# A change to a kernel

A Trainium2 kernel in raw Bass. Each change is traced through the code before it is run; then its result is given, and at the end why.

## The inputs

From the reference program:

~~~python
kernel_name = 'mk_seq_postln_d1_jaxref_r8_d91f28'
~~~

The reference program's inputs, by name, type and shape:

~~~text
L0_attn_x: float32 [8, 512, 256]
L0_attn_w_qkv: float32 [256, 768]
L0_attn_w_out: float32 [256, 256]
L0_ffn_gate_w: float32 [16, 256]
L0_ffn_gate_b: float32 [16]
L0_ffn_w1: float32 [16, 176, 256]
L0_ffn_b1: float32 [16, 176]
L0_ffn_w2: float32 [16, 256, 176]
L0_ffn_b2: float32 [16, 256]
L0_ffn_w3: float32 [16, 176, 256]
L0_ffn_b3: float32 [16, 176]
L0_ffn_ws1: float32 [352, 256]
L0_ffn_bs1: float32 [352]
L0_ffn_ws2: float32 [256, 352]
L0_ffn_bs2: float32 [256]
L0_ffn_ws3: float32 [352, 256]
L0_ffn_bs3: float32 [352]
~~~

## The kernel

This version passes the check below. Parts that the changes do not touch are left out, as marked.

~~~python
from contextlib import ExitStack
import numpy as np
import concourse.bass as bass
from concourse import mybir
P = 128
B, S, D = 8, 512, 256
HEADS, HD = 16, 16
E, H, HS, TOP_K = 16, 176, 352, 6
KD = D // P
QT = S // P
GH = 4
NG = HEADS // GH
# ... lines 13 to 17 left out
FILLS = 11
T_ALL = B * S
PAY = 276
ID_COL = D + E
CAP = T_ALL + P
UNUSED_ROW = E * CAP
PAD_RUNS = 16
BLOCKS = 207
UNROLL = 8
LAST_BLOCKS = BLOCKS % UNROLL
HK = H // 2
UP, W2_AT = 2 * H, 4 * H
W_COLS = W2_AT + 2 * D
W_E = 2 * W_COLS
BIAS_AT, BIAS_K, DOWN_K = 96, 98, 100
ST = 3
HALF = 2
HT_TOK = HALF * P
HALVES = T_ALL // HT_TOK
HC1 = 10
T1 = ST * HC1
T_SH = ST * HALVES
# ... lines 40 to 48 left out
ST_BANKS, SM_BANKS = 2, 3
assert SF % ST_BANKS == 0
# ... lines 51 to 109 left out
SCATTERS_LAST.update({(3, 0): 1, (3, 1): 1, (3, 2): 2, (3, 3): 1, (3, 4): 2})
RANK_AT = (0, 0)
ROWS_TILE = 1
FIRST_W_AT = {(0, 4): 0, (1, 0): 1, (1, 4): 2, (2, 0): 3, (2, 6): 4, (3, 2): 5}
EPILOGUE_AT = {2: ("t0", "t1"), 4: ("p0", "p1"), 7: ("x0", "x1"), 9: ("r",), 12: ("d",)}
NORMALIZE_TILE, SOFTMAX_TILE, STORE_X1_TILE, RANK_TILE = 5, 10, 9, 12
SCATTERS_UP_TO_INVERSE = 9
TABLE_TILES = (13, 14, 16)
W_ITEMS = ST + E
W_ORDER = (0, 1, 14, 2, 3, 4, 5, 6, 7, 8, 9, 10, 11, 12, 13, 15)
W_ITEM_AT = {2: 6, 4: 7, 6: 8, 9: 9, 12: 10, 15: 11, 18: 12, 21: 13, 24: 14}
W_LOAD_AT = {15: 12, 18: 13, 21: 14}
PACED_FROM, TILES_TO_SCATTERS = 9, (2, 3)
PADS_FROM, TILES_TO_PADS = 13, (3, 4)
W_FRONT, W_ON_SP = max(W_ITEM_AT.values()) + 1, min(W_LOAD_AT.values())
LATE_W = W_ITEMS - W_FRONT
LATE_TURNS = 2
LATE_W_AT = {3: ((0, 0),), 4: ((0, 1),), 7: ((1, 0),), 8: ((1, 1),), 11: ((2, 0),), 12: ((2, 1),), 15: ((3, 0), (3, 1))}
LATE_LOAD_AT = {5: 0, 8: 1, 12: 2, 15: 3}
LATE_CHECK = 4
assert all((e - (E - TOP_K)) * T_ALL >= P * UNROLL * (LATE_TURNS + 1) for e in W_ORDER[W_FRONT - ST:])
AFTER_SCORES, AFTER_ATTEND, AFTER_ROUTER, AFTER_RANK, AFTER_TABLES, AFTER_SCATTER = 2, 5, 9, 12, 13, 15
# ... lines 132 to 141 stand in the diff
def fills_of(g, s):
    done = sum(FILLS_OF_SUB[g][:s])
    return tuple(range(done, done + FILLS_OF_SUB[g][s]))
def key_of(stage, g=None):
    return [k for k in MISC if MISC[k] == stage and g in (None, k[0])][0]
def has(b, g, stage):
    first, last = isinstance(b, int) and b == 0, isinstance(b, int) and b == B - 1
    if first and stage in BATCH_BEFORE:
        return False
    return not (last and (stage in NEXT_BATCH or (stage == "m" and g == NG - 1)))
MISC_FIRST = [k for k in MISC if has(0, k[0], MISC[k])]
def fill_of(n, b=1):
    return n % 2, (b - 1) * (len(MISC) // 2) + (n + 1) // 2
def fill_no(b, key):
    if isinstance(b, int) and b == 0:
        return fill_of(len(PROLOGUE) + MISC_FIRST.index(key) + 1)
    keys = list(MISC)
    if isinstance(b, int) and b == B - 1:
        keys = [k for k in keys if has(b, k[0], MISC[k])]
    return fill_of(len(PROLOGUE) + len(MISC_FIRST) + keys.index(key) + 1, b)
FILLS_BEFORE_EPILOGUE = (
    len(PROLOGUE) + len(MISC_FIRST) + (B - 2) * len(MISC) + len([k for k in MISC if has(B - 1, k[0], MISC[k])])
)
assert len(MISC) % 2 == 0
def epilogue_fill(stage):
    return fill_of(FILLS_BEFORE_EPILOGUE + EPILOGUE.index(stage) + 1)
def postln_layer(nc, xT, x, wqk, wv, wo, gw, gb, ws, we, b13, b2s, out):
# ... lines 169 to 176 left out
    def sb(name, shape, dt=fp32, where=ctx):
        return where.enter_context(nc.sbuf_tensor(name, shape, dt))
    def sa(name, shape, dt=fp32):
        return sb(name, shape, dt, phase_a)
    with ctx:
        x1_d = nc.dram_tensor("x1_d", (T_ALL + P, D), fp32).ap()
        z_d = nc.dram_tensor("z_d", (T_ALL + P, D), fp32).ap()
# ... lines 184 to 243 left out
        before = sa("before", [P, P], bf16)
# ... lines 245 to 264 left out
        x1p = [sa(f"x1p{n}", [P, QT, PAY]) for n in range(2)]
        index = [sa(f"index{n}", [P, QT * TOP_K], u32) for n in range(2)]
        raw0 = probs[0][:].rearrange("p h t -> p (h t)")
        wqk_raw, wv_raw, wo_raw = raw0[:, 0:1024], raw0[:, 1024:1536], raw0[:, 1536:2048]
        phase_a.close()
        w_raw = [sb(f"w_raw{n}", [P, W_COLS], where=phase_w) for n in range(2)]
        phase_w.close()
        xb_hi = [sb(f"xb_hi{n}", [P, KD, P], f32r) for n in range(2)]
        xb_lo = [sb(f"xb_lo{n}", [P, KD, P], f32r) for n in range(2)]
        hb = [sb(f"hb{n}", [P, H]) for n in range(2)]
        hb_hi = [sb(f"hb_hi{n}", [P, KD, P], f32r) for n in range(2)]
        hb_lo = [sb(f"hb_lo{n}", [P, KD, P], f32r) for n in range(2)]
        sb("raw_end", [P, 2 * W_COLS - 4 * KD * P * 2 - 2 * H])
        late_raw = sb("late_raw", [P, W_COLS], where=phase_l)
        phase_l.close()
        hidden = [sb(f"hidden{n}", [P, HT_TOK]) for n in range(2)]
        h_hi = [sb(f"h_hi{n}", [P, HT_TOK], f32r) for n in range(2)]
        h_lo = [sb(f"h_lo{n}", [P, HT_TOK], f32r) for n in range(2)]
        X1T = [sb(f"x1T_{n}", [P, 2, KD, HT_TOK], f32r) for n in range(2)]
        w_shared = sb("ws_hi_lo", [P, ST, 2, 6, P], f32r)
        W = [w_shared[:, :, n] for n in range(2)]
        z_sb = [sb(f"z_sb{n}", [P, HALF, D], where=phase_z) for n in range(2)]
        x1T_raw = [sb(f"x1T_raw{n}", [P, KD, HT_TOK], where=phase_z) for n in range(2)]
        phase_z.close()
        y_sb = [sb(f"y_sb{n}", [P, D]) for n in range(4)]
        xb = [sb(f"xb{n}", [P, PAY]) for n in range(4)]
# ... lines 291 to 297 stand in the diff
        fin_mv = sb("fin_mv", [P, HALVES, HALF, 2])
        fin_var = sb("fin_var", [P, HALVES, HALF])
# ... lines 300 to 305 stand in the diff
        ov = psum[:, 6, :]
        shared = [psum[:, n, :] for n in (3, 7)]
        shared_late = [psum[:, n, :] for n in (6, 7)]
        PROLOGUE_BANKS = [psum[:, n, :] for n in (2, 0, 1, 3, 6, 7)]
        uv_ps = [psum[:, n, :] for n in range(2)]
        y_ps = [psum[:, 4 + n, :] for n in range(2)]
        xt_ps = [psum[:, n, :] for n in (2, 6)]
        ht_ps = [psum[:, n, :] for n in (3, 7)]
        tables_ps = psum[:, 3, :]
        wqk_loaded = sem("wqk_loaded")
        w_loaded = sem("w_loaded")
        gw_loaded = sem("gw_loaded")
        xT_loaded = sem("xT_loaded")
        xres_loaded = sem("xres_loaded")
        cleared = sem("cleared")
        ones_set = sem("ones_set")
        consts = sem("consts")
        warm_set = sem("warm_set")
        w_hi_done = sem("w_hi_done")
        w_lo_done = sem("w_lo_done")
        xT_hi_done = sem("xT_hi_done")
        xT_lo_done = sem("xT_lo_done")
# ... lines 328 to 374 left out
        late_w_lo = sem("late_w_lo")
        x1T_hi_done = sem("x1T_hi_done")
        x1T_lo_done = sem("x1T_lo_done")
        late_loaded = [sem(f"late_loaded{n}") for n in range(len(x1T_late))]
# ... lines 379 to 402 left out
        fin_loaded = [sem(f"fin_loaded{n}") for n in range(HALVES)]
# ... lines 404 to 410 left out
        fin_half_done = sem("fin_half_done")
        out_stored = sem("out_stored")
        block = ctx.enter_context(nc.Block())
        PARTS3 = ((0, 0), (0, 1), (1, 0))
        LAST = B - 1
        STEPS_R = 11
        STORED = 32
        SCATTERS = QT * TOP_K
        TABLE_STEPS = 11
        SUM_BANKS = 6
        RANKED = 3
        def x1T_of(hc):
            return x1T_d[hc // 2, :, :, hc % 2 * HT_TOK:hc % 2 * HT_TOK + HT_TOK]
        def raw_x1T(hc):
            if hc == HC1 + 1:
                return X1T[hc % 2][:, 1].bitcast(fp32), x1T_loaded[hc % 2], 16 * (hc // 2 + 1)
            if hc < HC1 + 1:
                return x1T_raw[hc % 2], x1T_loaded[hc % 2], 16 * (hc // 2 + 1)
            return x1T_late[hc - HC1 - 2], late_loaded[hc - HC1 - 2], 16
        def rows_of(flat, hc):
            rows = flat[hc * HT_TOK:hc * HT_TOK + HT_TOK]
# ... lines 432 to 442 stand in the diff
        def tokens_of(rows, t):
            return rows[t * S:t * S + S].rearrange("(q p) d -> p q d", p=P)
        def settle(eng, passed):
            eng.sem_inc(passed, 1)
        def moved(j0, k):
            return j0 + (k // UNROLL) * UNROLL, k % UNROLL
        def by_blocks(eng, body):
            for turn in range(LATE_TURNS):
                body(UNROLL * turn, turn == 0, False)
            with eng.Fori(0, BLOCKS // UNROLL - LATE_TURNS) as turn:
                body(UNROLL * turn + LATE_TURNS * UNROLL, False, False)
            body(BLOCKS - LAST_BLOCKS, False, True)
        def blocks_of(last):
            return LAST_BLOCKS if last else UNROLL
        def bank_of(T):
            return (T + T1 + (T >= T1)) % 2
        def sum_of(hc):
            if hc < HC1:
                return y_ps[(hc + HC1) % 2]
            return (y_ps[::-1] + xt_ps + ht_ps)[(hc - HC1) % SUM_BANKS]
        @block.sync
        def _(sp):
# ... lines 465 to 492 left out
            def iteration(b, par):
                last = isinstance(b, int) and b == LAST
                first = isinstance(b, int) and b == 0
# ... lines 496 to 525 left out
            def store_x1(t, tp):
                sp.wait_ge(t_lo_done, 4 * t + 4)
                sp.dma_start(tokens_of(x1_d, t), x1p[tp][:, :, 0:D]).then_inc(x1_stored, 16)
# ... lines 529 to 536 left out
            def load_x1T(hc):
                buf, loaded, _ = raw_x1T(hc)
                sp.wait_ge(x1_stored, STORED * (hc // 2 + 2))
                sp.dma_start(buf[:], x1T_of(hc)).then_inc(loaded, 16)
            def load_first_chunk():
# ... lines 542 to 548 left out
                for hc in range(2):
                    load_x1T(hc)
# ... lines 551 to 570 left out
                store_pads()
            def load_late_w(m):
                if m == 0:
                    sp.wait_ge(down_done, T1)
                else:
                    sp.wait_ge(late_w_lo, 2 * m)
                sp.dma_start(late_raw[:], we[W_ORDER[W_FRONT - ST + m]]).then_inc(late_w_loaded, 16)
            def load_blocks(j0, first, last):
                rows = []
                for q in range(0, UNROLL, 4):
                    rows += nc.values_load_multi_w_load_instructions(
                        table[0:1, bass.ds(j0 + q, 4)], engines=[mybir.EngineType.SP], min_val=0,
                        max_val=UNUSED_ROW, skip_runtime_bounds_check_because="clamped to the unused row")[1]
                if first:
                    sp.wait_ge(pad_stored, 16 * (E + 1))
                    for n in range(2):
                        sp.wait_ge(scattered[n], 16 * SCATTERS * (B // 2))
                    sp.wait_ge(x1T_lo_done, HC1 + 1)
                for k in range(blocks_of(last)):
                    if not (first and k < 4):
                        sp.wait_ge(xt_full, j0 + (k - 3))
                        sp.wait_ge(xb_used, j0 + (k - 3))
# ... lines 593 to 600 stand in the diff
                i = FINAL_ORDER[m]
                sp.wait_ge(fin_done, m + 1)
                if m >= NORMALIZED_BY_ACT:
                    sp.wait_ge(fin_half_done, m - NORMALIZED_BY_ACT + 1)
                sp.dma_start(rows_of(out, i), fin_x[i][:]).then_inc(out_stored, 16)
            table = tables[:].rearrange("o q j -> o (q j)")
            sp.sem_inc(x1_stored, STORED)
            sp.dma_start(bias[:], b13).then_inc(small_loaded, 16)
            sp.dma_start(b2_rows[:], b2s).then_inc(small_loaded, 16)
            load_stack(0, 0, 0)
            sp.wait_ge(xT_lo_done, 1)
            sp.dma_start(xT_raw[:], xT[1]).then_inc(xT_loaded, 16)
            load_stack(0, 0, 1)
            load_shift(0, 0, 0, 0)
            sp.wait_ge(small_loaded, 32)
            late = T_ALL + P - HC1 * HT_TOK
            sp.dma_start(z_d[HC1 * HT_TOK:T_ALL + P].rearrange("(q p) d -> p q d", p=P),
                         b2_rows[:].unsqueeze(1).to_broadcast([P, late // P, D])).then_inc(z_set, 16)
            sp.dma_start(x1_d[T_ALL:T_ALL + P], b2_rows[:]).then_inc(z_set, 16)
            sp.wait_ge(cleared, CLEARED)
            sp.wait_ge(consts, CONSTS)
            sp.dma_start(xs_d[UNUSED_ROW:UNUSED_ROW + P, :], pad_block[:]).then_inc(pad_stored, 16)
            sp.dma_start(pads_d, pad_block[:]).then_inc(pads_set, 16)
            for b in range(B):
                iteration(b, b % 2)
            shared_tiles()
            sp.wait_ge(tables_loaded, 64)
            by_blocks(sp, load_blocks)
            for n, src, dst in ((1, z_d, fin_z), (0, x1_d, fin_x)):
                sp.wait_ge(added[n], 16 * ((BLOCKS + 1 - n) // 2))
                for i in FINAL_ORDER[:FINAL_FIRST]:
                    load_final(i, src, dst)
            for i in FINAL_ORDER[FINAL_FIRST:]:
                load_final(i, x1_d, fin_x)
                load_final(i, z_d, fin_z)
            for m in range(HALVES):
                store_final(m)
            sp.wait_ge(out_stored, 16 * HALVES)
        @block.tensor
        def _(pe):
            def fill(no, banks=shared):
                bank, count = no
                pe.wait_ge(misc_free[bank], count - 1)
                return banks[bank], misc_full[bank]
            def three_pass(dst, lhs, rhs):
                n = 0
                for k in range(KD):
                    for a, b in PARTS3:
                        last = nc.tensor.matmul(dst, lhs(a, k), rhs(b, k), start=n == 0, stop=n == 3 * KD - 1)
                        n += 1
                return last
            def scores_for_max(G, par, g, f):
                n = FILLS * G + f
                bank = n % SM_BANKS
                if n >= SM_BANKS:
                    pe.wait_ge(sm_free, n - (SM_BANKS - 1))
                qt, heads = SCORE_FILLS[f]
# ... lines 658 to 665 left out
            def scores(G, par, g, s):
                for f in PROB_FILLS_OF_SUB[s]:
                    kt, heads = PROB_FILLS[f]
                    n = SF * G + f
                    if not (isinstance(n, int) and n < ST_BANKS):
# ... lines 671 to 679 left out
            def attend(G, par, g, kt):
                if kt == 0 and not (isinstance(G, int) and G == 0):
# ... lines 682 to 708 left out
            def transpose_rows(misc, full, src, k):
                for qt in range(QT):
                    last = nc.tensor.transpose(misc[:, qt * P:qt * P + P], src[:, qt, k * P:k * P + P], ident[:])
# ... lines 712 to 742 left out
            def misc_stage(b, g, stage, bank, tp=0):
                misc, full = bank
                if stage in QK:
                    project_qk(misc, full, b + 1, QK.index(stage))
# ... lines 747 to 756 left out
                elif stage[0] == "x":
                    if stage == "x0":
                        pe.wait_ge(x1_done, 2 * b)
                    transpose_rows(misc, full, x1p[tp], int(stage[1]))
# ... lines 761 to 764 left out
            def iteration(b, par):
                whole = isinstance(b, int)
# ... lines 767 to 809 left out
                        for bank in range(2):
                            pe.wait_ge(misc_free[bank], 3)
                        transpose_max(*fill(fill_of(len(PROLOGUE))), 0, 0)
            pe.wait_ge(ones_set, 2)
            pe.wait_ge(w_lo_done, 4)
            for b in range(B):
                iteration(b, b % 2)
            def epilogue(t):
                if t == 0:
                    for kt in (1, 2, 3):
                        attend(NG * B - 1, LAST % 2, NG - 1, kt)
                if t == ROWS_TILE:
                    transpose_out(NG * B - 1)
                for stage in EPILOGUE_AT.get(t, ()):
                    misc_stage(B, 0, stage, fill(epilogue_fill(stage), shared_late), LAST % 2)
            def shared_up(T):
                t, hc, n = T % ST, T // ST, bank_of(T)
                if T < ST:
                    pe.wait_ge(wt_lo, t + 1)
                if t == 0:
                    pe.wait_ge(x1T_lo_done, hc + 1)
                if T in (T1, T1 + 1):
# ... lines 832 to 838 stand in the diff
                last.then_inc(uv_tile_full, 1)
            def shared_down(T):
                t, hc, n = T % ST, T // ST, bank_of(T)
                pe.wait_ge(h_lo_done, T + 1)
                if t == 0 and hc in (HC1, HC1 + 1):
                    pe.wait_ge(y_out, BLOCKS - 1 + hc - HC1)
                elif t == 0 and 2 <= hc < HC1:
                    pe.wait_ge(z_done, hc - 1)
                elif t == 0 and hc >= HC1 + SUM_BANKS:
                    pe.wait_ge(z_done, hc - SUM_BANKS + 1)
                for j in range(HALF):
                    for m, (a, b) in enumerate(PARTS3):
                        last = nc.tensor.matmul(
                            sum_of(hc)[:, j * D:j * D + D], (h_hi, h_lo)[a][n][:, j * P:j * P + P],
                            W[b][:, t, 4:6, :].rearrange("p d n -> p (d n)"),
                            start=t == 0 and j == 0 and m == 0, stop=t == ST - 1 and m == 2, skip_group_check=True)
                last.then_inc(down_done, 1)
            def block_tables():
                pe.wait_ge(table_step, TABLE_STEPS)
                nc.tensor.transpose(tables_ps[0:4, 0:P], of_block[:], ident[:])
                for q in range(2):
                    last = nc.tensor.matmul(tables_ps[:, P + q * P:2 * P + q * P],
# ... lines 861 to 867 left out
            def block_up(j0, k, at, first):
# ... lines 869 to 871 left out
                else:
                    pe.wait_ge(hidden_done, T1 - 1 + k)
                pe.wait_ge(x_lo_done, j0 + (k + 1))
                nc.tensor.matmul(uv, select[0:BIAS_K, :], w_flat[0:BIAS_K, bass.ds(at + W_COLS + W2_AT, UP)],
                                 start=True, stop=False)
                for d in range(KD):
                    for a, b in PARTS3:
                        last = nc.tensor.matmul(uv, (xb_hi, xb_lo)[a][k % 2][:, d, :],
                                                w_flat[:, bass.ds(at + b * W_COLS + d * UP, UP)], start=False,
# ... lines 881 to 890 left out
            def block_down(j0, k, at, early):
# ... lines 892 to 894 left out
                else:
                    pe.wait_ge(z_done, HC1 - 1 + k)
                    pe.wait_ge(hb_ones, 2)
                y = y_ps[k % 2][:, 0:D]
                for d in range(KD):
                    for a, b in PARTS3:
                        rows = DOWN_K if (d, a, b) == (KD - 1, 0, 1) else HK
                        last = nc.tensor.matmul(y, (hb_hi, hb_lo)[a][k % 2][0:rows, d, :],
                                                w_flat[0:rows, bass.ds(at + b * W_COLS + W2_AT + d * D, D)],
# ... lines 904 to 906 left out
            def blocks(j0, first, last):
# ... lines 908 to 915 left out
                for k in range(count):
                    if not isinstance(j0, int) and k == LATE_CHECK:
                        pe.wait_ge(late_w_lo, 2 * LATE_W)
                    block_up(j0, k, ats[k], first)
                    if first and k == 0:
                        shared_down(T1 - 1)
# ... lines 922 to 930 left out
            for T in range(T1 - 1):
# ... lines 932 to 939 left out
            shared_up(T1 - 1)
            x_rows(0, 0)
            shared_down(T1 - 3)
            x_rows(0, 1)
            shared_down(T1 - 2)
# ... lines 945 to 948 left out
            end, k = BLOCKS - LAST_BLOCKS, LAST_BLOCKS - 1
            shared_up(T1)
            block_hT(end, k, False)
            block_down(end, k - 1, earlier[0], False)
            shared_up(T1 + 1)
            block_down(end, k, earlier[1], False)
            for T in range(T1 + 2, T_SH):
# ... lines 956 to 960 left out
        def _(act):
            def copy(dst, src, scale=1.0):
                return nc.scalar.activation(dst, src, ACT.Copy, scale=scale)
            def probabilities(G, fills):
                for f in fills:
# ... lines 966 to 968 left out
                    if not (isinstance(G, int) and G == 0):
# ... lines 970 to 973 left out
            def split_w(i):
                e = W_ORDER[i - ST] if i >= ST else None
                if e == AFTER_SCORES:
                    act.wait_ge(st_full, SF * NG * B)
                if e == AFTER_ATTEND:
                    act.wait_ge(pv_done, 4 * NG * B)
                if e == AFTER_ROUTER:
                    act.wait_ge(router_step, STEPS_R * B)
                    act.wait_ge(x1_stored, STORED * (B + 1))
                act.wait_ge(wt_loaded[i % 2], 16 * (i // 2 + 1))
                if i < ST:
                    copy(W[0][:, i], w_raw[i % 2][:, 0:6 * P].rearrange("p (s n) -> p s n", s=6)).then_inc(wt_hi, 1)
                else:
                    if i == ST:
                        act.wait_ge(mask_set, 3)
                    copy(w_all[:, e, 0, 0:W2_AT], w_raw[i % 2][:, 0:W2_AT])
                    copy(w_all[:, e, 0, W2_AT:W_COLS], w_raw[i % 2][:, W2_AT:W_COLS], row_mask[:, 0:1]).then_inc(
                        wt_hi, 1)
# ... lines 992 to 997 left out
            def misc_stage(b, g, stage, no, misc=None):
# ... lines 999 to 1005 left out
                if stage in QK:
                    tile = QK.index(stage)
                    scale = 0.25 if tile % 2 == 0 else 1.0
                    m = 4 * (b + 1) + tile
                    if tile % 2 == 0 and not (isinstance(b, int) and b == -1):
                        act.wait_ge(stack_loaded[tile // 2], 192 * (b + 1))
                    if not (isinstance(m, int) and m < 2):
# ... lines 1013 to 1015 left out
                elif stage[0] == "v":
                    f = int(stage[1])
                    dst = values[(b + 1) % 2 if isinstance(b, int) else g][:, 2 * f:2 * f + 2, :, 0:HD]
                    copy(dst, misc.rearrange("p (q h d) -> p q h d", q=2, h=HEADS)).then_inc(misc_free[bank], 1)
                elif stage == "m":
                    G = 4 * b + (g + 1)
                    if not (isinstance(G, int) and G == 0):
                        act.wait_ge(shift_step, 3 * G)
                    if not (isinstance(G, int) and G < 2):
                        act.wait_ge(shift_loaded, 48 * (G - 1))
                    copy(shift_parts[(g + 1) % 2][0][:], misc[0:E, 0:P], -1.0)
                    copy(shift[:], misc[0:E, 0:P], -1.0).then_inc(misc_free[bank], 1)
                elif stage[0] == "t":
                    k = int(stage[1])
                    if k == 0:
                        act.wait_ge(x1_stored, STORED * (t + 1))
                    transposed(misc, k).then_inc(misc_free[bank], 1)
                elif stage[0] == "x":
                    k = int(stage[1])
                    act.wait_ge(t_lo_done, 4 * t + (k + 1))
                    transposed(misc, k).then_inc(misc_free[bank], 1)
            def middle_part(nb, tile):
                act.wait_ge(rest_done, 4 * nb + (tile + 1))
                copy(parts[tile % 2][1][:, tile // 2, :], rest[:, tile % 2, :]).then_inc(part_m_done, 1)
            def read_attn(G):
                act.wait_ge(pv_done, 4 * G + 4)
                if not (isinstance(G, int) and G == 0):
                    act.wait_ge(recip_done, G)
                copy(attn_T[:], ov).then_inc(attn_T_done, 1)
            def router_softmax(t):
                act.wait_ge(router_step, STEPS_R * t + 3)
                nc.scalar.activation(expo[:], logits[:], ACT.Exp).then_inc(router_exp, 1)
# ... lines 1048 to 1056 stand in the diff
                for g in range(NG):
                    G = 4 * b + g
                    for s in range(SUBS):
                        probabilities(G, PROB_FILLS_OF_SUB[s][:PROBS_AHEAD[g][s]])
                        if s == READ_AT and not (whole and b == 0 and g == 0):
                            read_attn(G - 1)
                        stage = MISC.get((g, s))
                        if stage and has(b, g, stage):
                            misc_stage(b, 1 - par if stage[0] == "v" else g, stage, fill_no(b, (g, s)))
                        if (g, s) in PARTS_AT and not (whole and b == LAST):
                            middle_part(b + 1, PARTS_AT[g, s])
                        if (g, s) == SOFTMAX_AT and not (whole and b == 0):
                            router_softmax(b - 1)
                        if (g, s) == SPLIT_X_AT and not (whole and b == LAST):
                            split_x(b + 2)
                        if whole and b == LAST and (g, s) in FIRST_W_AT:
                            split_w(FIRST_W_AT[g, s])
                        if whole and b == LAST and (g, s) == SPLIT_FIRST_X1_AT:
                            split_x1(0)
                        probabilities(G, PROB_FILLS_OF_SUB[s][PROBS_AHEAD[g][s]:])
            act.wait_ge(wqk_loaded, 16)
            copy(WQK[0][:].rearrange("p k t m -> p (k t m)"), wqk_raw).then_inc(w_hi_done, 1)
# ... lines 1079 to 1104 left out
            def silu(T):
# ... lines 1106 to 1109 left out
                nc.scalar.activation(hidden[n][:], uv_ps[n][:, 0:HT_TOK], ACT.Silu,
                                     bias=bias[:, 0, T % ST:T % ST + 1]).then_inc(gated_done, 1)
            def high(T):
# ... lines 1113 to 1134 left out
            def weigh(j0, k, early):
# ... lines 1136 to 1139 left out
                elif k == 0:
                    for n in range(2):
                        act.wait_ge(z_stored[n], 16 * ((HC1 + 1 - n) // 2))
                nc.scalar.activation(y_sb[k % 4][:], y_ps[k % 2][:, 0:D], ACT.Copy,
                                     scale=combine[:, k:k + 1]).then_inc(y_out, 1)
            def split_late_w(m, half):
                e = W_ORDER[W_FRONT - ST + m]
                if half == 0:
# ... lines 1148 to 1157 left out
                    copy(w_all[:, e, 0, 0:W2_AT], late_raw[:, 0:W2_AT]).then_inc(late_w_hi, 1)
                else:
                    copy(w_all[:, e, 0, W2_AT:W_COLS], late_raw[:, W2_AT:W_COLS], row_mask[:, 0:1]).then_inc(
                        late_w_hi, 1)
            def blocks(j0, first, last):
                for k in range(blocks_of(last)):
# ... lines 1164 to 1167 left out
                    if not (last and k == LAST_BLOCKS - 1):
                        high_x(*moved(j0, k + 1), first)
                    block_silu(j0, k, first)
                    if first and k < 2:
                        store_z(HC1 - 2 + k)
                    if first and k == 2:
                        load_x1T(HC1 + 1)
                    for m, half in LATE_W_AT.get(j0 + k, ()) if isinstance(j0, int) else ():
# ... lines 1176 to 1184 left out
            def load_x1T(hc):
                buf, loaded, _ = raw_x1T(hc)
                act.wait_ge(x1_stored, STORED * (hc // 2 + 2))
                act.wait_ge(x1T_lo_done, hc - 1)
                if hc == HC1 + 1:
                    act.wait_ge(uv_tile_full, T1)
                act.dma_start(buf[:], x1T_of(hc)).then_inc(loaded, 16)
# ... lines 1192 to 1197 left out
            def store_x1(t, tp):
                act.wait_ge(t_lo_done, 4 * t + 4)
                act.dma_start(tokens_of(x1_d, t), x1p[tp][:, :, 0:D]).then_inc(x1_stored, 16)
                act.dma_start(x1T_d[t], t_raw[:]).then_inc(x1_stored, 16)
            for T in range(T1):
# ... lines 1203 to 1205 left out
                if T == 0:
                    load_x1T(2)
                if T % ST == ST - 1 and T // ST + 3 < HC1 + 1:
                    load_x1T(T // ST + 3)
                if T >= 1:
                    high(T - 1)
                if split_x1_of(T) is not None:
                    split_x1(split_x1_of(T))
                if T in W_ITEM_AT:
                    split_w(W_ITEM_AT[T])
# ... lines 1216 to 1224 left out
            high(T1 - 1)
            by_blocks(act, blocks)
            end, k = BLOCKS - LAST_BLOCKS, LAST_BLOCKS - 1
            high_h(end, k - 1, False)
            weigh(end, k - 2, False)
            act.wait_ge(late_w_lo, 2 * LATE_W)
            silu(T1)
            high_h(end, k, False)
            weigh(end, k - 1, False)
            silu(T1 + 1)
            high(T1)
            split_x1(HC1 + 1)
            weigh(end, k, False)
            for T in range(T1 + 2, T_SH):
                silu(T)
                high(T - 1)
                if split_x1_of(T) is not None:
                    split_x1(split_x1_of(T))
                if T >= FINAL_FROM + NORMALIZED_BEHIND:
                    normalized(T - FINAL_FROM - NORMALIZED_BEHIND)
            high(T_SH - 1)
            for m in range(T_SH - FINAL_FROM - NORMALIZED_BEHIND, HALVES):
                normalized(m)
        @block.vector
        def _(dve):
            def split_w(i):
                dve.wait_ge(wt_hi, i + 1)
                if i < ST:
                    nc.vector.tensor_tensor(W[1][:, i],
                                            w_raw[i % 2][:, 0:6 * P].rearrange("p (s n) -> p s n", s=6),
                                            W[0][:, i].bitcast(fp32), ALU.subtract).then_inc(wt_lo, 1)
                else:
                    e = W_ORDER[i - ST]
                    nc.vector.tensor_tensor(w_all[:, e, 1, :], w_raw[i % 2][:], w_all[:, e, 0, :].bitcast(fp32),
                                            ALU.subtract).then_inc(wt_lo, 1)
# ... lines 1260 to 1267 stand in the diff
                width, n = P * (qt + 1), len(heads)
                dve.wait_ge(sm_full, FILLS * G + (f + 1))
                src = sm[(FILLS * G + f) % SM_BANKS][:, 0:n * width].rearrange("p (h k) -> p h k", h=n)
                nc.vector.reduce_max(rowmax[gpar][:, heads[0]:heads[0] + n, qt], src, AX.X).then_inc(
                    sm_free, 1)
            def layer_norm_stats(src, f, step, base):
                for qt in (2 * f, 2 * f + 1):
                    last = nc.vector.bn_stats(stats[:, qt, :], src[:, qt, 0:D])
                last.then_inc(step, 1)
                dve.wait_ge(step, base + (2 * f + 1))
                settle(dve, passed_dve)
                for qt in (2 * f, 2 * f + 1):
                    last = nc.vector.bn_aggr(mean_var[:, qt, :], stats[:, qt, :])
                last.then_inc(step, 1)
            def normalize(buf, done, tiles=range(QT)):
                for qt in tiles:
                    last = nc.vector.tensor_scalar(buf[:, qt, 0:D], buf[:, qt, 0:D], mean_var[:, qt, 0:1],
                                                   rstd[:, qt:qt + 1], ALU.subtract, ALU.mult)
                last.then_inc(done, 1)
            def misc_stage(b, tp, stage, no):
                t = b - 1
                if stage[0] == "p":
# ... lines 1290 to 1292 left out
                    if f == 0:
                        dve.wait_ge(xres_loaded, 16 * (t + 1))
                        if not (isinstance(t, int) and t < 2):
                            dve.wait_ge(scattered[tp], (t - tp) * (8 * SCATTERS))
                    nc.vector.tensor_tensor(x1p[tp][:, 2 * f:2 * f + 2, 0:D],
                                            banks_of(b)[bank].rearrange("p (q d) -> p q d", q=2),
                                            x_res[:, 2 * f:2 * f + 2, :], ALU.add).then_inc(misc_free[bank], 1)
            def attn_stats(b, tp, f, no):
                dve.wait_ge(misc_free[no[0]], no[1])
                layer_norm_stats(x1p[tp], f, ln_step, 4 * (b - 1))
            def banks_of(b):
                return shared_late if isinstance(b, int) and b == B else shared
# ... lines 1305 to 1312 left out
            def split_shift(G, gpar, no, step):
                high, mid, low = shift_parts[gpar]
                if step == 0:
                    dve.wait_ge(misc_free[no[0]], no[1])
                    nc.vector.tensor_tensor(shift_rest[:], shift[:], high[:], ALU.subtract).then_inc(shift_step, 1)
# ... lines 1318 to 1320 left out
                else:
                    dve.wait_ge(shift_step, 3 * G + 2)
                    nc.vector.tensor_tensor(low[:], shift_rest[:], mid[:], ALU.subtract).then_inc(shift_step, 1)
# ... lines 1324 to 1334 left out
            def route(t, tp, no, part):
# ... lines 1336 to 1367 left out
                else:
# ... lines 1369 to 1374 left out
                    if not (isinstance(t, int) and t < 2):
                        ids = x1p[tp][:, :, ID_COL:ID_COL + 1].bitcast(i32)
                        nc.vector.tensor_scalar(ids, ids, 2 * S, None, ALU.add)
                    nc.vector.scalar_tensor_tensor(x1p[tp][:, :, D:ID_COL], marked[:, :, 0:E], TAKEN, gate[:],
# ... lines 1379 to 1381 left out
            def rank(t, tp, no):
# ... lines 1383 to 1397 left out
                nc.vector.tensor_scalar(index[tp][:].rearrange("p (q k) -> p q k", q=QT), top_place[:, :, 0:TOP_K],
                                        1.0, None, ALU.subtract).then_inc(index_done, 1)
            def expert_rows(no):
                dve.wait_ge(misc_free[no[0]], no[1])
                nc.vector.tensor_scalar(pad_rows[:], carry[0:1, :], 1.0, None, ALU.subtract).then_inc(pad_rows_done, 1)
                nc.vector.tensor_tensor(full_steps[:], carry[:].unsqueeze(2).to_broadcast([P, E, T_ALL // P]), step[:],
# ... lines 1404 to 1434 left out
            def iteration(b, par):
                whole = isinstance(b, int)
                for g in range(NG):
                    G = 4 * b + g
                    for s in range(SUBS):
# ... lines 1440 to 1454 left out
                        if not (whole and b == 0):
# ... lines 1456 to 1461 left out
                            if (g, s) in NORMALIZE_AT:
                                f = NORMALIZE_AT[g, s]
                                dve.wait_ge(rstd_step, 2 * b)
                                normalize(x1p[1 - par], x1_done, (2 * f, 2 * f + 1))
                            if (g, s) in ROUTE_AT:
                                route(b - 1, 1 - par, fill_no(b, key_of("r")), ROUTE_AT[g, s])
                        if whole and b == LAST and (g, s) in FIRST_W_AT:
                            split_w(FIRST_W_AT[g, s])
# ... lines 1470 to 1478 left out
            def epilogue(t):
# ... lines 1480 to 1490 left out
                if t == NORMALIZE_TILE:
                    dve.wait_ge(rstd_step, 2 * B)
                    for f in range(2):
                        normalize(x1p[LAST % 2], x1_done, (2 * f, 2 * f + 1))
# ... lines 1495 to 1517 left out
            for n, ((hi, lo), raw, names) in enumerate(
# ... lines 1519 to 1521 left out
                nc.vector.tensor_tensor(lo[:].rearrange(names), raw, hi[:].bitcast(fp32).rearrange(names),
# ... lines 1523 to 1551 left out
            def hide(T):
                n = bank_of(T)
                dve.wait_ge(gated_done, T + 1)
                nc.vector.scalar_tensor_tensor(hidden[n][:], uv_ps[n][:, HT_TOK:2 * HT_TOK],
                                               bias[:, 1, T % ST:T % ST + 1], hidden[n][:], ALU.add,
                                               ALU.mult).then_inc(hidden_done, 1)
            def low(T):
# ... lines 1559 to 1586 left out
            def split_late_w(m, half):
                e = W_ORDER[W_FRONT - ST + m]
                cols = slice(W2_AT * half, W_COLS if half else W2_AT)
                dve.wait_ge(late_w_hi, 2 * m + half + 1)
                nc.vector.tensor_tensor(w_all[:, e, 1, cols], late_raw[:, cols], w_all[:, e, 0, cols].bitcast(fp32),
                                        ALU.subtract).then_inc(late_w_lo, 1)
            def blocks(j0, first, last):
                for k in range(blocks_of(last)):
                    if not (first and k < 2):
                        low_h(*moved(j0, k - 2))
                    if not (last and k == LAST_BLOCKS - 1):
# ... lines 1598 to 1600 left out
                    if first and k == 0:
                        shared_out(HC1 - 1)
                    for m, half in LATE_W_AT.get(j0 + k, ()) if isinstance(j0, int) else ():
# ... lines 1604 to 1610 left out
            def final_stats(m):
                i = FINAL_ORDER[m]
                if i >= HC1:
# ... lines 1614 to 1621 left out
                settle(dve, passed_dve)
                for q in range(HALF):
                    last = nc.vector.bn_aggr(fin_mv[:, m, q, :], fin_stats[:, m, q, :])
                last.then_inc(fin_mv_done, 1)
            def normalized_half(m):
                i = FINAL_ORDER[m]
                dve.wait_ge(fin_shift_done, [first <= m for first, _ in FINAL_GROUPS].count(True))
                nc.vector.tensor_scalar(fin_x[i][:, 1, :], fin_x[i][:, 1, :], fin_rstd[:, m, 1:2], fin_shift[:, m, 1:2],
                                        ALU.mult, ALU.add).then_inc(fin_half_done, 1)
            def low_t(stage):
                no, k = epilogue_fill(stage), int(stage[1])
                dve.wait_ge(misc_free[no[0]], no[1])
                nc.vector.tensor_tensor(t_lo[:, k, :], t_raw[:, k, :], t_hi[:, k, :].bitcast(fp32),
                                        ALU.subtract).then_inc(t_lo_done, 1)
            for T in range(T1):
                for stage in EPILOGUE_AT.get(T - 1, ()):
                    if stage[0] in "tx":
                        low_t(stage)
                if T == T1 - 1:
                    shared_out(HC1 - 2)
                hide(T)
                if T >= 1:
# ... lines 1644 to 1654 stand in the diff
            by_blocks(dve, blocks)
            end, k = BLOCKS - LAST_BLOCKS, LAST_BLOCKS - 1
            low_h(end, k - 1)
            hide(T1)
            low_h(end, k)
            hide(T1 + 1)
            low(T1)
            low_x1(HC1 + 1)
            for T in range(T1 + 2, FINAL_FROM + HALVES):
                if T < T_SH:
                    hide(T)
                if T - 1 < T_SH:
                    low(T - 1)
                if T < T_SH and split_x1_of(T) is not None:
                    low_x1(split_x1_of(T))
                m = T - FINAL_FROM
                if m >= 0 and FINAL_ORDER[m] >= HC1:
                    final_add(m)
                if m >= 1:
                    final_aggregate(m - 1)
                if m >= 0:
                    final_stats(m)
            final_aggregate(HALVES - 1)
            for m in range(NORMALIZED_BY_ACT, HALVES):
                normalized_half(m)
        @block.gpsimd
        def _(pool):
# ... lines 1682 to 1712 left out
            def iteration(b, par):
                whole = isinstance(b, int)
# ... lines 1715 to 1731 left out
            def scatter(t, tp, n):
# ... lines 1733 to 1735 left out
                nc.gpsimd.indirect_dma_start(
                    out=xs_d[:, :], out_offset=bass.IndirectOffsetOnAxis(ap=index[tp][:, n:n + 1], axis=0),
                    in_=x1p[tp][:, n // TOP_K, :], in_offset=None).then_inc(scattered[tp], 16)
# ... lines 1739 to 1746 left out
            for n in range(2):
                nc.gpsimd.memset(x1p[n][:, :, ID_COL:PAY], 0.0).then_inc(cleared, 1)
# ... lines 1749 to 1758 left out
            nc.gpsimd.iota(pad_block[:, ID_COL:ID_COL + 1].bitcast(i32), pattern=[[1, 1]], base=T_ALL,
                           channel_multiplier=1).then_inc(consts, 1)
            for n in range(2):
                nc.gpsimd.iota(x1p[n][:, :, ID_COL:ID_COL + 1].bitcast(i32), pattern=[[P, QT]], base=n * S,
# ... lines 1763 to 1765 left out
            nc.gpsimd.iota(step[:], pattern=[[CAP, E], [P, T_ALL // P]], base=1, channel_multiplier=0,
# ... lines 1767 to 1788 left out
            def add_rows(j0, k, early):
# ... lines 1790 to 1792 left out
                elif k == 0:
                    for n in range(2):
                        pool.wait_ge(z_stored[n], 16 * ((HC1 + 1 - n) // 2))
# ... lines 1796 to 1835 left out
            for m in range(SUMS_AHEAD):
                final_sum(m)
            for m in range(HALVES):
# ... lines 1839 to 1841 left out
                if m + SUMS_AHEAD < HALVES:
                    final_sum(m + SUMS_AHEAD)
            final_inverse(len(FINAL_GROUPS) - 1)
def laid_out(i):
# ... lines 1846 to 1861 left out
    we = np.zeros((E, P, W_COLS), np.float32)
# ... lines 1863 to 1869 left out
    for row in range(2):
        we[:, BIAS_AT + row, W2_AT:W2_AT + H] = f["L0_ffn_b1"]
        we[:, BIAS_AT + row, W2_AT + H:W2_AT + UP] = f["L0_ffn_b3"]
        we[:, BIAS_AT + 2 + row, W2_AT + D:W_COLS] = f["L0_ffn_b2"]
# ... lines 1874 to 1886 left out
def kernel(**inputs):
# ... lines 1888 to 1895 left out
    args["out"] = nc.dram_tensor("out_0", (T_ALL, D), mybir.dt.float32, kind="ExternalOutput").ap()
# ... lines 1897 to 1899 left out
~~~

## The check

Each version is built for the chip and then run in the instruction-level simulator with its race detector on. The run must end, and the outputs must be finite and agree with the reference within bounds. A version can fail by a data race, a semaphore race, a deadlock, NaN or inf, wrong values, a read of memory that it has not written, or a refusal by the build. The simulator fills memory that was never written with NaN and refuses most reads of bytes that still belong to an earlier tile.

## Change 1, to the kernel above

~~~diff
--- before.py
+++ after.py
@@ -132,10 +132,11 @@
 FINAL_FIRST = 2
 FINAL_GROUPS = ((0, 4), (4, 8), (8, 12), (12, 14), (14, 16))
 NORMALIZED_BEHIND = 6
-FINAL_FROM, SUMS_AHEAD = T1 + 8, 3
+FINAL_FROM, SUMS_AHEAD = T1 + 6, 4
 NORMALIZED_BY_ACT = T_ALL // HT_TOK - 4
 FINAL_ORDER = tuple(range(T_ALL // HT_TOK))
-assert T_ALL <= P * (BLOCKS - LAST_BLOCKS - 4) and 4 * KD * HT_TOK * (T_ALL // HT_TOK - HC1 - 2) <= 4 * 2 * W_COLS
+X1T_LATE_AT = {9: 0, 10: 1, 13: 2, 14: 3}
+W_ITEM_BEHIND_STAGE = 9
 SPLIT_FIRST_X1_AT = (3, 4)
 CLEARED, CONSTS = 10, 14
 GAP, GAP2 = 352, 3160
@@ -291,7 +292,9 @@
         w_all = sb("we_hi_lo", [P, E, 2, W_COLS], f32r, phase_b)
         w_flat = w_all[:].rearrange("p e n c -> p (e n c)")
         phase_b.close()
-        x1T_late = [sb(f"x1T_late{n}", [P, KD, HT_TOK]) for n in range(HALVES - HC1 - 2)]
+        homes = [(x1p[n][:].rearrange("p q c -> p (q c)"), h) for n in range(2) for h in range(2)] + [(late_raw[:], 0)]
+        x1T_late = [home[:, h * KD * HT_TOK:(h + 1) * KD * HT_TOK].rearrange("p (k t) -> p k t", k=KD)
+                    for home, h in homes[:HALVES - HC1 - 2]]
         fin_x = [sb(f"fin_x{n}", [P, HALF, D]) for n in range(HALVES)]
         fin_z = [sb(f"fin_z{n}", [P, HALF, D]) for n in range(HALVES)]
         fin_stats = sb("fin_stats", [P, HALVES, HALF, 6])
@@ -300,6 +303,7 @@
         fin_less = sb("fin_less", [P, HALVES, HALF])
         fin_rstd = sb("fin_rstd", [P, HALVES, HALF])
         fin_shift = sb("fin_shift", [P, HALVES, HALF])
+        X1T_tail = [sb(f"x1T_tail{n}", [P, 2, KD, HT_TOK], f32r) for n in range(HALVES - HC1 - 2)]
         psum = ctx.enter_context(nc.psum_tensor("psum", [P, 8, S], fp32))
         st = [psum[:, n, :] for n in range(ST_BANKS)]
         sm = [psum[:, n, :] for n in (2, 4, 5)]
@@ -432,11 +436,15 @@
             if hc == HC1 + 1:
                 return rows.rearrange("(q p) d -> p q d", p=P)
             return rows.rearrange("(p q) d -> p q d", q=HALF)
+        def x1_halves(hc):
+            return X1T[hc % 2] if hc <= HC1 + 1 else X1T_tail[hc - HC1 - 2]
         def in_order(src, dst, hc):
             if hc == HC1 + 1:
                 return src[:], dst
             return (src[:].rearrange("p k (t q) -> p k q t", q=HALF), dst.rearrange("p k (q t) -> p k q t", q=HALF))
         def split_x1_of(T):
+            if T >= T1 + 2:
+                return HC1 + T - T1 if HC1 + T - T1 < HALVES else None
             if T // ST + 1 == HC1:
                 return HC1 if T % ST == 0 else None
             return T // ST + 1 if T % ST == 1 and T // ST + 1 < HALVES else None
@@ -593,8 +601,12 @@
                     sp.dma_start(xb[k % 4][:], xs_d[bass.ds(rows[k], P), :]).then_inc(xb_loaded[k % 4], 16)
                     if isinstance(j0, int) and j0 + k in LATE_LOAD_AT:
                         load_late_w(LATE_LOAD_AT[j0 + k])
-                    if last and k < len(x1T_late):
-                        load_x1T(HC1 + 2 + k)
+                    if isinstance(j0, int) and j0 + k in X1T_LATE_AT:
+                        load_x1T(HC1 + 2 + X1T_LATE_AT[j0 + k])
+                    if last and k == 0:
+                        for hc in range(HC1 + 2 + len(X1T_LATE_AT), HALVES):
+                            sp.wait_ge(late_w_lo, 2 * LATE_W)
+                            load_x1T(hc)
             def load_final(i, src, dst):
                 sp.dma_start(dst[i][:], rows_of(src, i)).then_inc(fin_loaded[i], 16)
             def store_final(m):
@@ -832,7 +844,7 @@
                     pe.wait_ge(hb_done, BLOCKS - 1 + T - T1)
                 elif T >= 2:
                     pe.wait_ge(hidden_done, T - 1)
-                src = X1T[hc % 2]
+                src = x1_halves(hc)
                 for i in range(2):
                     last = three_pass(uv_ps[n][:, i * HT_TOK:(i + 1) * HT_TOK], lambda a, k: W[a][:, t, 2 * i + k, :],
                                       lambda b, k: src[:, b, k, :])
@@ -1048,9 +1060,9 @@
             def split_x1(hc):
                 src, loaded, value = raw_x1T(hc)
                 act.wait_ge(loaded, value)
-                if hc >= 2 and hc != HC1 + 1:
+                if 2 <= hc <= HC1:
                     act.wait_ge(uv_tile_full, ST * (hc - 1))
-                raw, high = in_order(src, X1T[hc % 2][:, 0], hc)
+                raw, high = in_order(src, x1_halves(hc)[:, 0], hc)
                 copy(high, raw).then_inc(x1T_hi_done, 1)
             def iteration(b, par):
                 whole = isinstance(b, int)
@@ -1260,8 +1272,8 @@
             def low_x1(hc):
                 src = raw_x1T(hc)[0]
                 dve.wait_ge(x1T_hi_done, hc + 1)
-                raw, high = in_order(src, X1T[hc % 2][:, 0].bitcast(fp32), hc)
-                low = in_order(src, X1T[hc % 2][:, 1], hc)[1]
+                raw, high = in_order(src, x1_halves(hc)[:, 0].bitcast(fp32), hc)
+                low = in_order(src, x1_halves(hc)[:, 1], hc)[1]
                 nc.vector.tensor_tensor(low, raw, high, ALU.subtract).then_inc(x1T_lo_done, 1)
             def maxima(G, g, f, gpar):
                 qt, heads = SCORE_FILLS[f]
@@ -1644,11 +1656,13 @@
                     low(T - 1)
                 if split_x1_of(T) is not None:
                     low_x1(split_x1_of(T))
-                if T in W_ITEM_AT:
+                if T in W_ITEM_AT and T < W_ITEM_BEHIND_STAGE:
                     split_w(W_ITEM_AT[T])
                 if T >= 5 and (T - 5) % ST == 0 and T < T1 - 1:
                     shared_out((T - 5) // ST)
                 epilogue(T)
+                if T in W_ITEM_AT and T >= W_ITEM_BEHIND_STAGE:
+                    split_w(W_ITEM_AT[T])
             low_x(0, 0, True)
             weights_of(0, 0)
             low(T1 - 1)
~~~

### Trace

1. Hunks in order.
 - Constants: `FINAL_FROM` goes from T1 + 8 to T1 + 6 and `SUMS_AHEAD` from 3 to 4. One assert goes. `X1T_LATE_AT` and `W_ITEM_BEHIND_STAGE` appear.
 - Allocation: `x1T_late` stops being its own tensors under `w_all` and becomes views of `x1p[0]`, `x1p[1]`, and possibly `late_raw`. `X1T_tail` (4 × 4096 B) is added after `fin_shift`.
 - `x1_halves` and `split_x1_of`: chunks 12 to 15 use `X1T_tail`, split at T1 + 2 to T1 + 5.
 - SP: the late loads move from the last body to blocks 9, 10, 13 and 14.
 - PE, ACT and DVE take their operands from `x1_halves`. ACT's `uv_tile_full` wait now covers hc 2 to 10 only.
 - DVE: `split_w` for T >= 9 moves behind `epilogue(T)`.

2. Shapes of the views. HALVES = 16 and HC1 = 10, so there are 4 late chunks and `homes[:4]` is x1p[0] twice, then x1p[1] twice. Each x1p row holds 4·276 = 1104 floats. The views take 0:512 and 512:1024 and reshape to [P, 2, 256], so they are in bounds. `late_raw` is the fifth home and is not taken. `range(HC1 + 2 + 4, 16)` is empty, so the extra loop emits nothing.

3. Does a load into x1p overtake the old readers? At the first body SP waits `scattered[n]` >= 16·24·4, which is every scatter of both buffers. For hc = 12, `x1_stored` >= 32·8 covers t = 0..6, and x1p[0] was last used at t = 6. For hc = 14 it is 32·9, which covers t = 7 in x1p[1]. Those waits close the question for the old contents.

4. `X1T_tail`: its offset from the start of `w_all` is fin_x 32768 + fin_z 32768 + stats 768 + mv 256 + four times 128 = 67072 B. It ends at 83456 B. One expert is 2·1216·4 = 9728 B, so the tail lies under experts 6 to 8. ACT writes it first at T1 + 2, after `weigh(end, k, False)`, which reads the last block's `y_ps`. PE completes matmuls in order. The wait inside `weigh` is partly left out, but that read must follow the last down product, after which no expert weight is read. No fault is visible here.

5. `uv_tile_full` wait dropped for hc >= 12: each of these has its own tail buffer, so no reuse needs guarding. Chunk 12 is split at T1 + 2 and first read by PE at T = T1 + 6 (hc = T // 3 = 12). `x1T_lo_done` >= 13 guards it. The split order is 10, 11, 12, 13, 14, 15, and DVE's `low_x1` follows the same order: chunk 11 before the loop, 12 at T1 + 2. The counts match.

6. DVE order for T >= 9. At T = 9 item 9 (expert 5) is now split after the epilogue. DVE still runs `hide(9)` first, and ACT's split only feeds it. The SP load of item 11 needs `wt_lo` for item 9. Whether `epilogue(9)` waits on anything behind that load is in omitted lines; the printed part, `rstd_step` and the misc waits, shows no such wait.

7. `FINAL_FROM` = T1 + 6: the loop runs to T1 + 22 and T_SH = T1 + 18. For m = 10, T = T1 + 16, while `final_add` needs the sum of chunk 10, whose last tile is T1 + 2. For m = 15, T = T1 + 21, past the last tile T1 + 17. PE waits `z_done` >= hc − 5 only from hc = 16 on, so never. ACT's `normalized` runs at T >= T1 + 12. `final_sum` is left out. Nothing printed makes a cycle.

8. Where is x1p? It is a `sa` tensor, so `phase_a.close()` releases its bytes before the block-phase tensors are placed. Question: does anything live during the blocks sit there? Sum of the later tensors that are live together, per partition:
 - xb_hi, xb_lo, hb, hb_hi, hb_lo, raw_end: 2048 + 2048 + 1408 + 2048 + 2048 + 128 = 9728
 - hidden, h_hi, h_lo: 6144, running 15872
 - X1T: 8192, running 24064
 - ws_hi_lo: 18432, running 42496
 - y_sb 4096 + xb 4416: running 51008
 - we_hi_lo: 16·9728 = 155648, running 206656

 The Trainium skill's SBUF page gives about 208 KiB = 212992 B usable after the descriptor scratch. That leaves 6336 B, less everything allocated before phase A. The two x1p buffers take 8832 B, with `index` (192 B) behind them. They cannot lie wholly outside this set.

9. Which part do they hit? x1p and `index` are the last phase A allocations, and `w_all` ends the later set. The code names `AFTER_SCATTER` = 15: expert 15 is the one held until the scatters end, and scatters read exactly x1p and `index`. The last expert occupies bytes 196928 to 206656 of the set. With at most 212992 B, x1p[0] starts no later than absolute 203968, so at least 2688 B of it fall inside expert 15. Phase A's exact size is left out, but the sum forces an overlap under that limit.

10. Follow the accesses. SP at blocks 9, 10, 13 and 14 issues `sp.dma_start(buf[:], x1T_of(hc)).then_inc(loaded, 16)` into x1p. At block 15 it issues `load_late_w(3)` into `late_raw`. ACT at block 15 runs `copy(w_all[:, e, 0, 0:W2_AT], late_raw...)` with e = W_ORDER[15] = 15, and DVE then writes `w_all[:, 15, 1, cols]`. Do those wait for the chunk loads? `late_loaded` is waited for only in `split_x1(12..15)`, after the blocks. Whether a wait on `late_w_loaded` covers them is left open here: the DMA page states that completion is not FIFO per issuing engine. If it does not, a DMA write and an engine write reach the same bytes with no order.

11. Even if the loads land first, the expert 15 split overwrites the chunk. If they land last, the expert's weights are damaged for the last blocks. The old placement, under expert 0 and loaded in the last body, avoided this; the deleted assert stated that condition.

12. Weighing. The first fault met is the unordered write pair between the x1T_late loads in x1p and the split of expert 15, at blocks 9 to 15. Wrong values would follow behind it. The doubt is the unseen phase A total and the exact SBUF limit: were x1p wholly above `w_all`, steps 3 to 7 find nothing and the version would pass. The forecast is a data race.

Verdict before the run: it fails with a data race (chance of passing: 35 in 100).

### Result

The version read memory that it had not written, or went out of bounds.

~~~text
RuntimeError: Attempt to read data for sbuf tensor x1p0 (id: 102) accessed memory that's potentially conflicting with
  - we_hi_lo (line 179, 
~~~

## Trying a fix

Steps 9 to 11 found it: `x1p0` and `we_hi_lo` share bytes of expert 15. The cut message hides the reader, likely `split_x1(12)` after the late split. The raw chunks need bytes unused until the end: expert 0's, free only in the last body.

~~~diff
--- before.py
+++ after.py
@@ -136,5 +136,5 @@
 NORMALIZED_BY_ACT = T_ALL // HT_TOK - 4
 FINAL_ORDER = tuple(range(T_ALL // HT_TOK))
-X1T_LATE_AT = {9: 0, 10: 1, 13: 2, 14: 3}
+assert T_ALL <= P * (BLOCKS - LAST_BLOCKS - 4) and 4 * KD * HT_TOK * (T_ALL // HT_TOK - HC1 - 2) <= 4 * 2 * W_COLS
 W_ITEM_BEHIND_STAGE = 9
 SPLIT_FIRST_X1_AT = (3, 4)
@@ -293,7 +293,5 @@
         w_flat = w_all[:].rearrange("p e n c -> p (e n c)")
         phase_b.close()
-        homes = [(x1p[n][:].rearrange("p q c -> p (q c)"), h) for n in range(2) for h in range(2)] + [(late_raw[:], 0)]
-        x1T_late = [home[:, h * KD * HT_TOK:(h + 1) * KD * HT_TOK].rearrange("p (k t) -> p k t", k=KD)
-                    for home, h in homes[:HALVES - HC1 - 2]]
+        x1T_late = [sb(f"x1T_late{n}", [P, KD, HT_TOK]) for n in range(HALVES - HC1 - 2)]
         fin_x = [sb(f"fin_x{n}", [P, HALF, D]) for n in range(HALVES)]
         fin_z = [sb(f"fin_z{n}", [P, HALF, D]) for n in range(HALVES)]
@@ -602,10 +600,6 @@
                     if isinstance(j0, int) and j0 + k in LATE_LOAD_AT:
                         load_late_w(LATE_LOAD_AT[j0 + k])
-                    if isinstance(j0, int) and j0 + k in X1T_LATE_AT:
-                        load_x1T(HC1 + 2 + X1T_LATE_AT[j0 + k])
-                    if last and k == 0:
-                        for hc in range(HC1 + 2 + len(X1T_LATE_AT), HALVES):
-                            sp.wait_ge(late_w_lo, 2 * LATE_W)
-                            load_x1T(hc)
+                    if last and k < len(x1T_late):
+                        load_x1T(HC1 + 2 + k)
             def load_final(i, src, dst):
                 sp.dma_start(dst[i][:], rows_of(src, i)).then_inc(fin_loaded[i], 16)
~~~

The four chunks take 8192 of expert 0's 9728 bytes. Their loads follow `xt_full` and `xb_used` waits past its at most 32 blocks, so no weight is read there again. `X1T_tail` moves up to bytes 75264 to 91648, experts 7 to 9, first written behind the last `weigh`. The tail splits, `FINAL_FROM` and `SUMS_AHEAD` stay. A second fault in the tail, where `final_sum` is left out, remains possible but looks unlikely. Chance of passing: 85 in 100.

The patched version passed the check.

The run confirms that the x1T_late placement passes with the `X1T_tail` splits, `FINAL_FROM` and `SUMS_AHEAD` kept; it does not name the reader, and no kept hunk was tested alone. The patch cures the fault (it was not run on a chip) and gives up the loads at blocks 9 to 14. The message names `we_hi_lo` but no expert; that the shared bytes are expert 15's is inferred, since the sizes of phase A are left out. "free only in the last body" is false: those bytes are free after at most 32 blocks, inside `Fori`; the last body is the first unrolled place after that.

## Why change 1 failed

The deciding rule is the check's: most reads of bytes that still belong to another tensor are refused. Before the change, the chunks were separate tensors at the start of `w_all`, loaded in the last body; the deleted assert demanded that they fit there and that expert 0 be finished.

A chip would be harmed too (not run). Even with every load landed early, expert 15's values replace the chunk, and shared-expert outputs come out wrong.

The trace in hindsight. Steps 8 to 11 reached the real overlap, and their byte sums recount correctly. Step 10 did not settle whether the wait on `late_w_loaded` covers the chunk loads, and step 12 is wrong: "The first fault met is the unordered write pair". What was not tested is the check's own rule, which refuses the later read of the chunk under the name `x1p0`. The step put an unordered pair above the failure that the real order, with the loads into `x1p[0]` issued six and five blocks before the split of expert 15 and covered by its wait on `late_w_loaded`, leads to.

Its doubt, "were x1p wholly above `w_all`", could hold only with more usable SBUF than step 8 counts, where 6336 B cannot hold 8832 B. Step 9 also claims more than it shows with "at least 2688 B of it fall inside expert 15": it gives only a latest start for `x1p[0]`, and a lower start could shrink or remove that overlap. Expert 14 is split while `x1p` is still in use, so `x1p` does not lie under expert 14, and `AFTER_SCATTER` = 15 points to expert 15; phase A's omitted size would settle it.

The pair named in step 10 stands in the failing code if the shared bytes are expert 15's, but it is ordered: SP issues `load_late_w(3)` behind the chunk loads on the same queue, all over 128 partitions, and ACT waits for its full count on `late_w_loaded` before the split, though `late_loaded` is waited on only in `split_x1`. No run reported it. The patched version does not have it, since no chunk is loaded into `x1p` there.

To carry over. When a buffer is moved into bytes that another tensor also uses, such as those of a closed allocation phase, list every write to the shared bytes through the other tensor between the buffer's load and its last read, and every read through the other tensor, after that load, of values written before it. If a write falls between load and read and is ordered with both, expect the simulator to refuse the read, as it does most reads of bytes that still belong to another tensor.
